# A change to a kernel

A Trainium2 kernel in Tile for eight cores. Each change is traced through the code before it is run; then its result is given, and at the end why.

## The inputs

From the reference program:

~~~python
kernel_name = 'mk_metaformer_d1_conv_nhwc384_1a5eb8'
_drawn_inputs = setup_float32
def setup_float32(seed: int = 0):
    np.random.seed(seed)
    _w = jnp.asarray
    def _rec_inputs():
        import jax
        import jax.numpy as jnp
        _gk = jax.random.key(0)
        x = -0.0005963 + 1.001 * jax.random.normal(jax.random.fold_in(_gk, 1), (8, 32, 32, 384), jnp.float32)
        return x
    x = _rec_inputs()
    def _L0_conv_setup():
        import jax, jax.numpy as jnp
        import numpy as np
        B, H, W, DIM = (8, 32, 32, 384)
        HEAD_DIM = 32
        NUM_HEADS = DIM // HEAD_DIM
        ATTN_DIM = NUM_HEADS * HEAD_DIM
        GP_NUM = 20
        key = jax.random.key(0)
        k1, k2, k3, k4 = jax.random.split(key, 4)
        x = jax.random.normal(k1, (B, H, W, DIM), dtype=jnp.float32)
        W_qkv = jax.random.normal(k2, (DIM, 3 * ATTN_DIM), dtype=jnp.float32) * DIM ** (-0.5)
        gp_w = jax.random.normal(k3, (GP_NUM, DIM), dtype=jnp.float32) * DIM ** (-0.5)
        t_param = jnp.ones((1,), dtype=jnp.float32)
        W_proj = jax.random.normal(k4, (ATTN_DIM, DIM), dtype=jnp.float32) * ATTN_DIM ** (-0.5)
        return {'x': x, 'W_qkv': W_qkv, 'gp_w': gp_w, 't_param': t_param, 'W_proj': W_proj}
    _L0_conv_all = _L0_conv_setup()
    _L0_conv_in = {k: v for k, v in _L0_conv_all.items() if k in ('W_qkv', 'gp_w', 't_param', 'W_proj', )}
    del _L0_conv_all
    def _L0_ffn_setup():
        import jax, jax.numpy as jnp
        import numpy as np
        D_MODEL = 384
        D_FF = 1536
        key = jax.random.key(0)
        k_x, k1, k2, k3, k4 = jax.random.split(key, 5)
        std = 0.02
        return {'x': jax.random.normal(k_x, (16, 2048, D_MODEL), dtype=jnp.float32), 'c_fc_1': std * jax.random.normal(k1, (1536, 32), dtype=jnp.float32), 'c_fc_2': std * jax.random.normal(k2, (1, 12), dtype=jnp.float32), 'c_proj_1': std * jax.random.normal(k3, (32, 1536), dtype=jnp.float32), 'c_proj_2': std * jax.random.normal(k4, (12, 1), dtype=jnp.float32)}
    _L0_ffn_all = _L0_ffn_setup()
    _L0_ffn_in = {k: v for k, v in _L0_ffn_all.items() if k in ('c_fc_1', 'c_fc_2', 'c_proj_1', 'c_proj_2', )}
    del _L0_ffn_all
    return {
        "x": x,
        "L0_conv_W_qkv": _L0_conv_in["W_qkv"],
        "L0_conv_gp_w": _L0_conv_in["gp_w"],
        "L0_conv_t_param": _L0_conv_in["t_param"],
        "L0_conv_W_proj": _L0_conv_in["W_proj"],
        "L0_ffn_c_fc_1": _L0_ffn_in["c_fc_1"],
        "L0_ffn_c_fc_2": _L0_ffn_in["c_fc_2"],
        "L0_ffn_c_proj_1": _L0_ffn_in["c_proj_1"],
        "L0_ffn_c_proj_2": _L0_ffn_in["c_proj_2"],
    }
def setup_float32(seed=0):
    import zlib
    import numpy as np
    out = dict(_drawn_inputs(seed))
    spreads = {}
    factors = {'L0_conv_gp_w': 8.0,
     'L0_ffn_c_fc_1': 8.0,
     'L0_ffn_c_fc_2': 8.0,
     'L0_ffn_c_proj_1': 8.0,
     'L0_ffn_c_proj_2': 8.0}
    for name, (base, spread) in spreads.items():
        noise = np.random.default_rng([zlib.crc32(name.encode()), seed]).standard_normal(out[name].shape)
        drawn = base * np.exp(spread * noise) if base else spread * noise
        out[name] = jnp.asarray(drawn.astype(out[name].dtype))
    for name, factor in factors.items():
        out[name] = (out[name] * factor).astype(out[name].dtype)
    return out
def setup_inputs():
    return {k: jnp.asarray(v).astype(jnp.bfloat16) for k, v in setup_float32(0).items()}
~~~

## The kernel

This version passes the check below.

~~~python
from concourse import mybir
from concourse.masks import make_identity
from concourse.replica_groups import get_cc_xor_peer_info
BF = mybir.dt.bfloat16
F32 = mybir.dt.float32
AF = mybir.ActivationFunctionType
ALU = mybir.AluOpType
AX = mybir.AxisListType
NH = 12
NT = 8
GP = 20
SCALE = 32.0 ** -0.5
LEAD0 = 12
LEAD = 16
RAMP = (6, 14, 22, 30)
EARLY = 8
SEQ = [0, 2, 1, 3, 4, 6, 5, 7, 8, 10, 9, 11]
NDUP = 5
NWARM = 20
PERM = [0, 2, 4, 6, 1, 3, 5, 7]
CHUNKS = [[0], [1], [2, 3], [4, 5], [6, 7]]
def input_shard_spec():
    return {"x": (("core_a", "core_b", "hbm"), None, None, None)}
def kernel(tc, ins, outs):
    nc = tc.nc
    x = ins["x"]
    out = outs[0]
    with tc.sbuf_pool(name="sb", bufs=1) as sb, tc.psum_pool(name="ps", bufs=2) as ps, \
            tc.sbuf_pool(name="wk", bufs=2) as wk:
        epool_cm = tc.sbuf_pool(name="ep", bufs=1)
        ep = epool_cm.__enter__()
        def pst(tag, dt=F32):
            n = 1024 if tag == "g" else 512
            return ps.tile([128, n if dt == F32 else 2 * n], dt, name="ps_" + tag, tag=tag,
                           bufs={"s": 3, "g": 2, "z": 1}[tag])
        xsb = sb.tile([128, NT, 416], BF, name="xsb")
        xv = x[0].rearrange("h w c -> (h w) c").rearrange("(t p) c -> p t c", p=128)
        tp = sb.tile([128, 1], BF, name="tp")
        wx = sb.tile([128, 3, 1184], BF, name="wx")
        gpin = sb.tile([GP, NH, 32], BF, name="gpin")
        wpx = sb.tile([128, 4, 416], BF, name="wpx")
        wpn = sb.tile([128, 3, 416], BF, name="wpn")
        f1 = sb.tile([128, 12, 32], BF, name="f1")
        p1 = sb.tile([32, 1536], BF, name="p1")
        c2 = sb.tile([32, 12], BF, name="c2")
        c2p = sb.tile([128, 12], BF, name="c2p")
        ms = tc.manual_schedule()
        ms.__enter__()
        nc.sync.dma_start(out=xsb[:, 0:2, 0:384], in_=xv[:, 0:2, :])
        nc.scalar.dma_start(out=xsb[:, 2:4, 0:384], in_=xv[:, 2:4, :])
        nc.sync.dma_start(out=xsb[:, 4:6, 0:384], in_=xv[:, 4:6, :])
        nc.scalar.dma_start(out=xsb[:, 6:8, 0:384], in_=xv[:, 6:8, :])
        nc.gpsimd.dma_start(out=tp[:], in_=ins["L0_conv_t_param"][:].unsqueeze(0).broadcast_to([128, 1]))
        nc.scalar.dma_start(out=gpin[:], in_=ins["L0_conv_gp_w"][:, :].flatten().rearrange("(h g d) -> g h d", h=NH, g=GP))
        nc.scalar.dma_start(out=c2[:], in_=ins["L0_ffn_c_fc_2"][:, :].broadcast_to([32, 12]))
        nc.sync.dma_start(out=wx[:, :, 0:1152], in_=ins["L0_conv_W_qkv"].rearrange("(k p) c -> p k c", p=128))
        nc.sync.dma_start(out=c2p[:], in_=ins["L0_ffn_c_proj_2"].rearrange("e o -> o e").broadcast_to([128, 12]))
        nc.sync.dma_start(out=wpn[:, :, 0:384], in_=ins["L0_conv_W_proj"].rearrange("(k p) c -> p k c", p=128))
        def late_loads():
            for q in range(4):
                nc.sync.dma_start(out=wpx[32 * q:32 * q + 32, :, 0:384],
                                  in_=ins["L0_conv_W_proj"][256:384, :].rearrange("(h d) c -> d h c", d=32))
            nc.sync.dma_start(out=f1[:], in_=ins["L0_ffn_c_fc_1"].rearrange("(i p) j -> p i j", p=128))
            nc.sync.dma_start(out=p1[:], in_=ins["L0_ffn_c_proj_1"][:, :])
        ident = sb.tile([128, 128], BF, name="ident")
        make_identity(nc, ident[:])
        mhalf = sb.tile([128, 4], F32, name="mhalf")
        nc.gpsimd.memset(mhalf[:], -0.5)
        mone = sb.tile([128, 4], F32, name="mone")
        nc.gpsimd.memset(mone[:], -1.0)
        ones = sb.tile([128, 32], BF, name="ones")
        nc.vector.memset(ones[:], 1.0)
        bd = sb.tile([128, 3, 4, GP], BF, name="bd")
        nc.vector.memset(bd[:], 0.0)
        gwt = sb.tile([128, NT, NH, 32], BF, name="gwt")
        nc.gpsimd.memset(gwt[:, :, :, GP:32], 0.0)
        gwzt = ep.tile([128, 2, 2, NT, 64], BF, name="gwzt")
        nc.vector.memset(gwzt[:], 0.0)
        epst = sb.tile([128, 1], F32, name="epst")
        nc.vector.memset(epst[:], 1e-6)
        tf = sb.tile([128, 4], F32, name="tf")
        rt = sb.tile([128, 1], F32, name="rt")
        dummy = sb.tile([128, 1], F32, name="dummy")
        nc.scalar.activation(tf[:, 0:1], tp[:], AF.Abs)
        nc.scalar.activation(tf[:, 1:2], tf[:, 0:1], AF.Exp, scale=-1.0)
        nc.scalar.activation(tf[:, 1:2], tf[:, 1:2], AF.Ln, bias=1.0)
        nc.scalar.activation(tf[:, 2:3], tp[:], AF.Relu)
        wz = ep.tile([128, 512], BF, name="wz")
        nc.vector.memset(wz[:], 0.0)
        pw = pst("g")
        def warm(n):
            for i in range(n):
                nc.tensor.matmul(pw[:, 0:512], lhsT=wz[:, 0:128], rhs=wz[:], start=True, stop=True)
        warm(NWARM)
        K1 = sb.tile([32, 32, 12], BF, name="K1")
        K2 = sb.tile([128, 32, 12], BF, name="K2")
        cs = sb.tile([32, 1], F32, name="cs")
        BDP = {}
        def make_bd(part):
            if part == 0:
                pg = BDP["p"] = pst("z", BF)
                for Q in range(3):
                    nc.tensor.transpose(pg[:, Q * 32:Q * 32 + GP],
                                        gpin[:, 4 * Q:4 * Q + 4, :].rearrange("g h d -> g (h d)"), ident[0:GP, 0:GP])
                return
            pg = BDP["p"]
            for j in range(4):
                r = slice(32 * j, 32 * j + 32)
                nc.vector.tensor_copy(bd[r, :, j, :], pg[r, 0:96].rearrange("p (q g) -> p q g", q=3)[:, :, 0:GP])
        def make_m():
            nc.vector.reduce_sum(cs[:], c2[:], axis=AX.X)
            nc.vector.tensor_scalar(cs[:], cs[:], 1.0 / 384.0, None, ALU.mult)
            nc.vector.tensor_scalar(K1[:], K1[:], cs[:], None, ALU.subtract)
            pm = pst("z", BF)
            for kc in range(3):
                nc.tensor.transpose(pm[:, kc * 32:kc * 32 + 32],
                                    K1[:].rearrange("p j e -> p (j e)")[:, kc * 128:kc * 128 + 128], ident[0:32, 0:32])
            nc.vector.tensor_copy(wx[:, :, 1152:1184], pm[:, 0:96].rearrange("p (k j) -> p k j", k=3))
        mv = sb.tile([128, NT, 2], F32, name="mv")
        rstd = sb.tile([128, NT], F32, name="rstd")
        std = sb.tile([128, NT], F32, name="std")
        xh = sb.tile([128, NT, 384], BF, name="xh")
        xT = sb.tile([128, 3, 1024], BF, name="xT")
        pT = [pst("s", BF) for _ in range(3)]
        def l_stats(t):
            st = wk.tile([128, 6], F32, name="st", bufs=8)
            nc.vector.bn_stats(st[:], xsb[:, t, 0:384])
            return st
        def l_norm(t):
            nc.vector.tensor_scalar(xh[:, t, :], xsb[:, t, 0:384], mv[:, t, 0:1], rstd[:, t:t + 1], ALU.subtract, ALU.mult)
            for kc in range(3):
                nc.tensor.transpose(pT[kc][:, t * 128:(t + 1) * 128], xh[:, t, kc * 128:(kc + 1) * 128], ident[:])
        def l_rstd(a):
            nc.gpsimd.tensor_scalar(rstd[:, a], mv[:, a, 1], 1e-6, None, ALU.add)
            nc.gpsimd.tensor_tensor(rstd[:, a], rstd[:, a], mhalf[:, 0:4], ALU.pow)
        make_bd(0)
        sts = [l_stats(t) for t in range(4)]
        for t in range(4):
            nc.vector.bn_aggr(mv[:, t, :], sts[t][:])
        l_rstd(slice(0, 4))
        sts = [l_stats(t) for t in range(4, 8)]
        for t in range(4):
            nc.vector.bn_aggr(mv[:, 4 + t, :], sts[t][:])
        l_rstd(slice(4, 8))
        nc.gpsimd.affine_select(out=K1[:], in_=c2[:].unsqueeze(1).to_broadcast([32, 32, 12]), pattern=[[-1, 32], [0, 12]],
                                compare_op=ALU.is_equal, fill=0.0, base=0, channel_multiplier=1)
        for t in range(4):
            l_norm(t)
        make_bd(1)
        for t in range(4, 8):
            l_norm(t)
        warm(5)
        nc.scalar.activation(dummy[:], tf[:, 2:3], AF.Exp, scale=-1.0)
        nc.vector.tensor_copy(xT[:, 0, :], pT[0][:])
        nc.scalar.copy(xT[:, 1, :], pT[1][:])
        nc.vector.tensor_copy(xT[:, 2, :], pT[2][:])
        qkT = sb.tile([128, 3328], F32, name="qkT", tag="big", bufs=1)
        qkv_ = qkT[:].bitcast(BF)[:, 0:6144].rearrange("p (q w n) -> p q w n", q=3, w=2)
        qkR = ep.tile([128, 3, 2, 1024], BF, name="qkR")
        def rot_qk(Q):
            for a, b in ((0, 64), (64, 0)):
                nc.sync.dma_start(out=qkR[a:a + 64, Q, :, :], in_=qkv_[b:b + 64, Q, :, :])
        def qk_half(Q, w, half, tag, eng, p=None, po=0):
            if p is None:
                p = pst(tag)
            for kc in range(3):
                nc.tensor.matmul(p[:, po:po + 512], lhsT=wx[:, kc, w * 384 + Q * 128:w * 384 + Q * 128 + 128],
                                 rhs=xT[:, kc, half * 512:half * 512 + 512], start=(kc == 0), stop=(kc == 2))
            d = qkv_[:, Q, w, half * 512:half * 512 + 512]
            if eng == "a":
                nc.scalar.copy(d, p[:, po:po + 512])
            elif eng == "v":
                nc.vector.tensor_copy(d, p[:, po:po + 512])
        def qk_chunk(Q, w, c8):
            p = pst("s")
            for kc in range(3):
                nc.tensor.matmul(p[:, 0:128], lhsT=wx[:, kc, w * 384 + Q * 128:w * 384 + Q * 128 + 128],
                                 rhs=xT[:, kc, c8 * 128:c8 * 128 + 128], start=(kc == 0), stop=(kc == 2))
            nc.scalar.copy(qkv_[:, Q, w, c8 * 128:c8 * 128 + 128], p[:, 0:128])
        E = {}
        Z = {}
        GT = {}
        GZ = {}
        D = {}
        PVP = {}
        VV = {}
        rz = sb.tile([128, NH, NT], F32, name="rz")
        gwT = sb.tile([128, 3, 1024], BF, name="gwT")
        gwR = ep.tile([128, 3, 1024], BF, name="gwR")
        vsb = sb.tile([128, NT, 384], BF, name="vsb")
        outT = sb.tile([128, NH, 256], BF, name="outT")
        def s_half(h, mt, half):
            Q, j = divmod(SEQ[h], 4)
            src = qkv_
            if half == 0:
                E[h, mt] = ep.tile([128, 1024], BF, name="E", tag="E", bufs=29)
            elif h > 0 or mt >= NDUP:
                j = (j + 2) % 4
                src = qkR
            r = slice(32 * j, 32 * j + 32)
            p = pst("s")
            nc.tensor.matmul(p[:], lhsT=src[r, Q, 1, mt * 128:mt * 128 + 128],
                             rhs=src[r, Q, 0, half * 512:half * 512 + 512], start=True, stop=True)
            nc.scalar.activation(E[h, mt][:, half * 512:half * 512 + 512], p[:], AF.Exp, scale=SCALE)
        ZP = {}
        def zp_bank(w):
            if w not in ZP:
                ZP[w] = pst("z")
            return ZP[w]
        FRESH = {}
        def fresh(w):
            f = FRESH.setdefault(w, True)
            FRESH[w] = False
            return f
        def z_part(h, mt):
            z = zp_bank(h - 2)
            st = fresh(h - 2)
            for nt in range(NT):
                nc.tensor.matmul(z[:, 256 + nt * 32:288 + nt * 32], lhsT=E[h, mt][:, nt * 128:nt * 128 + 128], rhs=ones[:],
                                 start=(st and nt == 0), stop=(mt == NT - 1), skip_group_check=True)
        def gz_buf(h):
            return gwzt[:, SEQ[h] % 2, (h // 4 * 2 + h % 2) % 2]
        def z_rec(h):
            nc.vector.reciprocal(rz[:, h, :], zp_bank(h - 2)[:, 256:512].rearrange("p (t c) -> p t c", c=32)[:, :, 0])
            o = 32 * (SEQ[h] % 2)
            nc.gpsimd.tensor_tensor(gz_buf(h)[:, :, o:o + GP], gwt[:, :, SEQ[h], 0:GP],
                                    rz[:, h, :].unsqueeze(2).to_broadcast([128, NT, GP]), ALU.mult)
        def z_tr(h):
            p = pst("s", BF)
            hi = SEQ[h] % 4 // 2
            for u in range(4):
                for half in range(2):
                    r = 64 * ((hi + half) % 2)
                    nc.tensor.transpose(p[r:r + 64, u * 128:u * 128 + 128], gz_buf(h)[:, 4 * half + u, :], ident[:],
                                        tile_position=(0, r))
            GT[h] = ep.tile([128, 512], BF, name="gzT", bufs=2)
            nc.scalar.copy(GT[h][:], p[:, 0:512])
        def g_half(h, mt, half):
            Q, j = divmod(SEQ[h], 4)
            src = gwT
            if half == 0:
                GZ[h, mt] = pst("g")
            else:
                j = (j + 2) % 4
                src = gwR
            r = slice(32 * j, 32 * j + 32)
            nc.tensor.matmul(GZ[h, mt][:, half * 512:half * 512 + 512], lhsT=src[r, Q, mt * 128:mt * 128 + 128],
                             rhs=GT[h][r, :], start=True, stop=True)
        def ttr(h, mt):
            if mt == 0:
                D[h] = wk.tile([128, NT], F32, name="D", bufs=3)
            e = E[h, mt]
            nc.vector.tensor_tensor_reduce(out=e[:], in0=GZ[h, mt][:], in1=e[:], scale=1.0, scalar=1e-8, op0=ALU.mult,
                                           op1=ALU.add, accum_out=D[h][:, mt:mt + 1])
        def vprep(h, a, b):
            rd = wk.tile([128, NT], F32, name="rd", bufs=3)
            n = b - a
            nc.gpsimd.tensor_tensor(rd[:, 0:n], D[h][:, a:b], mone[:, 0:n], ALU.pow)
            vv = wk.tile([128, 4, 32], BF, name="vv", bufs=3)
            nc.gpsimd.tensor_tensor(vv[:, 0:n, :], vsb[:, a:b, 32 * SEQ[h]:32 * SEQ[h] + 32],
                                    rd[:, 0:n].unsqueeze(2).to_broadcast([128, n, 32]), ALU.mult)
            for m in range(a, b):
                VV[h, m] = vv[:, m - a, :]
        def pv(h, mt):
            z = zp_bank(h)
            st = fresh(h)
            for q in range(4):
                nc.tensor.matmul(z[32 * q:32 * q + 32, 0:256], lhsT=VV[h, mt],
                                 rhs=E[h, mt][:, q * 256:q * 256 + 256], start=st, stop=(mt == NT - 1),
                                 tile_position=(0, 32 * q), skip_group_check=True)
        def pv_evac(h):
            nc.scalar.copy(outT[:, SEQ[h], :], zp_bank(h)[:, 0:256])
        LGE = {}
        def lg_part(Q, half, p=None, po=0):
            if p is None:
                p = pst("s")
            for u in range(4):
                t = 4 * half + u
                nc.tensor.matmul(p[:, po + u * 80:po + u * 80 + 80], lhsT=qkv_[:, Q, 0, t * 128:t * 128 + 128],
                                 rhs=bd[:, Q, :, :].rearrange("p j g -> p (j g)"), start=True, stop=True,
                                 skip_group_check=True)
            lg = wk.tile([128, 16, GP], BF, name="lge")
            nc.scalar.activation(lg[:].rearrange("p a g -> p (a g)"), p[:, po:po + 320], AF.Exp, scale=rt[:])
            LGE[Q, half] = lg
        gsum = sb.tile([128, 3, 2, 16], F32, name="gsum")
        def lg_norm(Q, half):
            lg = LGE[Q, half]
            s = gsum[:, Q, half, :]
            nc.vector.reduce_sum(s, lg[:], axis=AX.X)
            nc.vector.reciprocal(s, s)
            nc.gpsimd.tensor_tensor(gwt[:, 4 * half:4 * half + 4, 4 * Q:4 * Q + 4, 0:GP],
                                    lg[:].rearrange("p (t j) g -> p t j g", t=4),
                                    s.rearrange("p (t j) -> p t j", t=4).unsqueeze(3).to_broadcast([128, 4, 4, GP]), ALU.mult)
        def lg_tr(Q, eng):
            p = pst("s", BF)
            for t in range(NT):
                nc.tensor.transpose(p[:, t * 128:t * 128 + 128],
                                    gwt[:, t, 4 * Q:4 * Q + 4, :].rearrange("p j g -> p (j g)"), ident[:])
            if eng == "a":
                nc.scalar.copy(gwT[:, Q, :], p[:])
            else:
                nc.vector.tensor_copy(gwT[:, Q, :], p[:])
            for a, b in ((0, 64), (64, 0)):
                nc.sync.dma_start(out=gwR[a:a + 64, Q, :], in_=gwT[b:b + 64, Q, :])
        make_m()
        pq = pst("g")
        pk = pst("g")
        qk_half(0, 0, 0, None, "a", pq, 0)
        qk_half(0, 1, 0, None, "v", pk, 0)
        qk_half(0, 0, 1, None, "a", pq, 512)
        qk_half(0, 1, 1, None, "v", pk, 512)
        rot_qk(0)
        late_loads()
        nc.vector.tensor_tensor(tf[:, 1:2], tf[:, 1:2], tf[:, 2:3], ALU.add)
        nc.vector.reciprocal(rt[:], tf[:, 1:2])
        nc.vector.scalar_tensor_tensor(std[:], mv[:, :, 1], 1e-6, rstd[:], ALU.add, ALU.mult)
        def f_v(t2):
            p = pst("g")
            for u in range(2):
                t = 2 * t2 + u
                for kc in range(3):
                    nc.tensor.matmul(p[:, u * 512:u * 512 + 416], lhsT=xT[:, kc, t * 128:t * 128 + 128],
                                     rhs=wx[:, kc, 768:1184], start=(kc == 0), stop=(kc == 2))
            pv3 = p[:].rearrange("p (u c) -> p u c", u=2)
            nc.vector.tensor_copy(vsb[:, 2 * t2:2 * t2 + 2, :], pv3[:, :, 0:384])
            for u in range(2):
                t = 2 * t2 + u
                nc.vector.tensor_scalar(xsb[:, t, 384:416], pv3[:, u, 384:416], std[:, t:t + 1], None, ALU.mult)
        def f_lg():
            p = pst("g")
            for half in range(2):
                lg_part(0, half, p, 512 * half)
        def f_qk(Q, w):
            p = pst("g")
            qk_half(Q, w, 0, None, None, p, 0)
            qk_half(Q, w, 1, None, None, p, 512)
            nc.vector.tensor_copy(qkv_[:, Q, w, :], p[:])
        fill = {0: [(f_lg,)], 1: [(lg_norm, 0, 0), (f_v, 0)], 2: [(lg_norm, 0, 1), (f_v, 1)], 4: [(lg_tr, 0, "v")], 5: [(f_v, 2)],
                6: [(f_v, 3)], 9: [(z_rec, 0)], 11: [(z_tr, 0)]}
        for e in range(LEAD0):
            s_half(*divmod(e, NT), 0)
            s_half(*divmod(e, NT), 1)
            if e >= 2 and e - 2 < NT:
                z_part(0, e - 2)
            for f, *ar in fill.get(e, []):
                f(*ar)
        f1T = sb.tile([64, 6, 128], BF, name="f1T")
        p1T = sb.tile([128, 12, 32], BF, name="p1T")
        WPT = wk.tile([128, 3, 384], BF, name="wpT", bufs=1)
        def x_f1():
            p = pst("s", BF)
            for k in range(6):
                nc.tensor.transpose(p[0:64, k * 128:k * 128 + 128], f1[:, 2 * k:2 * k + 2, :].rearrange("p i j -> p (i j)"),
                                    ident[:])
            nc.scalar.copy(f1T[:].rearrange("p k i -> p (k i)"), p[0:64, 0:768])
        def x_p1():
            p = pst("s", BF)
            for i in range(12):
                nc.tensor.transpose(p[:, i * 32:i * 32 + 32], p1[:, i * 128:i * 128 + 128], ident[0:32, 0:32])
            nc.scalar.copy(p1T[:].rearrange("p i j -> p (i j)"), p[:, 0:384])
        def x_wpt(kc):
            p = pst("s", BF)
            for Q in range(3):
                nc.tensor.transpose(p[:, Q * 128:Q * 128 + 128], wpn[:, Q, kc * 128:kc * 128 + 128], ident[:])
            nc.scalar.copy(WPT[:, kc, :], p[:, 0:384])
        def x_wpm():
            p = pst("s")
            for Q in range(2):
                for kc in range(3):
                    nc.tensor.matmul(p[:, Q * 32:Q * 32 + 32], lhsT=WPT[:, kc, 128 * Q:128 * Q + 128], rhs=wx[:, kc, 1152:1184],
                                     start=(Q == 0 and kc == 0), stop=(kc == 2), skip_group_check=True)
            for h in range(4):
                for kc in range(3):
                    for q in range(4):
                        nc.tensor.matmul(p[32 * q:32 * q + 32, 64 + h * 32:96 + h * 32],
                                         lhsT=WPT[:, kc, 256 + 32 * h:288 + 32 * h], rhs=wx[:, kc, 1152:1184],
                                         start=False, stop=(kc == 2), tile_position=(0, 32 * q), skip_group_check=True)
            nc.scalar.copy(wpn[:, 0:2, 384:416], p[:, 0:64].rearrange("p (h j) -> p h j", h=2))
            nc.scalar.copy(wpx[:, :, 384:416], p[:, 64:192].rearrange("p (h j) -> p h j", h=4))
        def x_k2():
            for r in range(4):
                rr = slice(32 * r, 32 * r + 32)
                nc.gpsimd.affine_select(out=K2[rr], in_=c2p[rr].unsqueeze(1).to_broadcast([32, 32, 12]),
                                        pattern=[[-1, 32], [0, 12]], compare_op=ALU.is_equal, fill=0.0, base=0,
                                        channel_multiplier=1)
        t32 = {}
        def x_gelu_table():
            nc.scalar.activation(dummy[:], tf[:, 2:3], AF.Gelu)
        outN = sb.tile([128, 2, 4, 256], BF, name="outN")
        PA = {}
        def x_nat(h):
            Q, j = divmod(SEQ[h], 4)
            for q in range(4):
                nc.sync.dma_start(out=outN[32 * j:32 * j + 32, Q, q, :], in_=outT[32 * q:32 * q + 32, SEQ[h], :])
        def x_proj(t):
            if not t32:
                t32["t"] = sb.tile([128, 3328], F32, name="t32", tag="big", bufs=1)
            p = pst("s")
            for Q in range(2):
                nc.tensor.matmul(p[:, 0:416], lhsT=outN[:, Q, t // 2, (t % 2) * 128:(t % 2) * 128 + 128],
                                 rhs=wpn[:, Q, :], start=(Q == 0), stop=False, skip_group_check=True)
            nc.tensor.matmul(p[:, 0:416], lhsT=ident[:], rhs=xsb[:, t, :], start=False, stop=True, skip_group_check=True)
            nc.scalar.copy(t32["t"][:, t * 416:t * 416 + 416], p[:, 0:416])
        extras = {}
        def add(s, f, *a):
            extras.setdefault(s, []).append((f, a))
        for w in range(2):
            for c8 in range(8):
                add(8 * w + c8, qk_chunk, 1, w, c8)
                add(24 + 8 * w + c8, qk_chunk, 2, w, c8)
        add(15, rot_qk, 1)
        add(17, lg_part, 1, 0)
        add(19, lg_part, 1, 1)
        add(20, lg_norm, 1, 0)
        add(21, lg_norm, 1, 1)
        add(24, lg_tr, 1, "v")
        add(39, rot_qk, 2)
        add(41, lg_part, 2, 0)
        add(43, lg_part, 2, 1)
        add(44, lg_norm, 2, 0)
        add(45, lg_norm, 2, 1)
        add(49, lg_tr, 2, "v")
        add(47, x_k2)
        add(52, x_f1)
        add(54, x_p1)
        add(57, x_wpt, 0)
        add(59, x_wpt, 1)
        add(61, x_wpt, 2)
        add(65, x_wpm)
        add(84, x_gelu_table)
        for t in range(8):
            add(87 + t, x_proj, t)
        NS = NH * NT
        emitted = LEAD0
        zdone = NT - 1
        later = {}
        pvq = {}
        win = {"w": -1, "open": 0, "z": [(1, m) for m in range(NT) if 8 + m > zdone], "p": []}
        def at(s, f, *a):
            later.setdefault(s, []).append((f, a))
        def run(fl):
            for f, a in fl:
                f(*a)
        def window(s):
            w = win["w"]
            if w >= NH or s < win["open"]:
                return
            zav = [u for u in win["z"] if 8 * u[0] + u[1] <= emitted - 3 or emitted == NS]
            pav = [u for u in win["p"] if pvq.get(u, 1000) <= s]
            rem = len(win["z"]) + len(win["p"])
            left = max(1, 8 * w + 10 - s + 1)
            n = max(2, -(-rem // left)) if w < NH - 1 else 4
            if w < 0:
                n = 3
            first, second = (zav, pav) if len(win["z"]) >= len(win["p"]) else (pav, zav)
            if len(first) < 2 <= len(second):
                first, second = second, first
            take = (first + second)[:n]
            for u in [u for u in take if u in zav]:
                z_part(*u)
                win["z"].remove(u)
            for u in [u for u in take if u in pav]:
                pv(*u)
                win["p"].remove(u)
            if not win["z"] and not win["p"]:
                if w >= 0:
                    pv_evac(w)
                    if w < 8:
                        at(s + 1, x_nat, w)
                if w + 2 < NH:
                    at(s + 1, z_rec, w + 2)
                    at(s + 2, z_tr, w + 2)
                win["w"] = w = w + 1
                win["open"] = s + 2 if w < NH - 1 else s + 1
                win["z"] = [(w + 2, m) for m in range(NT)] if w + 2 < NH else []
                win["p"] = [(w, m) for m in range(NT)] if w < NH else []
        if True:
            for s in range(NS + 6):
                if s >= NS and win["w"] >= NH:
                    break
                want = min(NS, LEAD0 + s + 1 + sum(s >= r for r in RAMP))
                es = list(range(emitted, want))
                emitted = max(emitted, want)
                ev = later.pop(s, [])
                if s < NS:
                    h, mt = divmod(s, NT)
                    for half in range(2):
                        g_half(h, mt, half)
                for e in es:
                    for half in range(2):
                        s_half(*divmod(e, NT), half)
                run([x for x in ev if x[0] is z_rec])
                if s < NS:
                    ttr(h, mt)
                    if mt % 2 == 1:
                        vprep(h, mt - 1, mt + 1)
                        for m in (mt - 1, mt):
                            pvq[h, m] = s + (3 if s < NS - 3 else 2)
                window(s)
                run([x for x in ev if x[0] is not z_rec])
                run(extras.pop(s, []))
        assert not later and not extras, (later, extras)
        epool_cm.__exit__(None, None, None)
        tl = tc.sbuf_pool(name="tl", bufs=1)
        tl_ = tl.__enter__()
        tt = t32["t"]
        mv2 = sb.tile([128, NT, 2], F32, name="mv2")
        rs2 = sb.tile([128, NT], F32, name="rs2")
        yb = sb.tile([128, NT, 2, 32], BF, name="yb")
        yT = sb.tile([64, 1024], BF, name="yT")
        zT = sb.tile([128, 1024], BF, name="zT")
        osb = xh
        outg = tl_.tile([128, 8, NT, 384], BF, name="outg")
        PP = {}
        def t_proj(c2_):
            ks = (2 * c2_, 2 * c2_ + 1)
            if c2_ < 2:
                p = pst("g")
                bank = [p[:, 0:416], p[:, 512:928]]
            else:
                bank = [pst("s")[:, 0:416], pst("s" if c2_ == 2 else "z")[:, 0:416]]
            for h in range(EARLY, NH):
                for k, bk in zip(ks, bank):
                    t = PERM[k]
                    q = t // 2
                    nc.tensor.matmul(bk, lhsT=outT[32 * q:32 * q + 32, SEQ[h], (t % 2) * 128:(t % 2) * 128 + 128],
                                     rhs=wpx[32 * q:32 * q + 32, SEQ[h] - 8, :], start=(h == EARLY), stop=(h == NH - 1),
                                     skip_group_check=True)
            for k, bk in zip(ks, bank):
                PP[k] = bk
        def tvw(k):
            t = PERM[k]
            return tt[:, t * 416:t * 416 + 416]
        def t_add(k):
            nc.vector.tensor_tensor(tvw(k), PP[k], tvw(k), ALU.add)
        def t_stat(ks):
            for k in ks:
                st = wk.tile([128, 6], F32, name="st", bufs=8)
                nc.vector.bn_stats(st[:], tvw(k)[:, 0:384])
                nc.vector.bn_aggr(mv2[:, k, :], st[:])
            a = slice(ks[0], ks[-1] + 1)
            nc.gpsimd.tensor_scalar(rs2[:, a], mv2[:, a, 1], 1e-5, None, ALU.add)
            nc.gpsimd.tensor_tensor(rs2[:, a], rs2[:, a], mhalf[:, 0:len(ks)], ALU.pow)
        def t_y(ks):
            py = pst("g", BF)
            n = len(ks) * 128
            for i, k in enumerate(ks):
                nc.vector.tensor_scalar(yb[:, k, :, :], tvw(k)[:, 384:416].unsqueeze(1).to_broadcast([128, 2, 32]),
                                        rs2[:, k:k + 1], None, ALU.mult)
                nc.tensor.transpose(py[0:64, i * 128:i * 128 + 128], yb[:, k, :, :].rearrange("p r j -> p (r j)"), ident[:])
            nc.vector.tensor_copy(yT[:, ks[0] * 128:ks[0] * 128 + n], py[0:64, 0:n])
        def t_ffn(ks):
            n = len(ks) * 128
            cc_ = slice(ks[0] * 128, ks[0] * 128 + n)
            nb = 3 if len(ks) == 1 else 2
            pz = pst("s")
            cnt = 0
            for u in range(6 // nb):
                p = pst("g")
                for b in range(nb):
                    for r in range(2):
                        nc.tensor.matmul(p[:, r * 512 + b * n:r * 512 + b * n + n],
                                         lhsT=f1T[32 * r:32 * r + 32, nb * u + b, :], rhs=yT[32 * r:32 * r + 32, cc_],
                                         start=True, stop=True, skip_group_check=True)
                hT = wk.tile([128, 2, 512], BF, name="hT", bufs=3)
                nc.scalar.activation(hT[:, :, 0:nb * n], p[:].rearrange("p (r x) -> p r x", r=2)[:, :, 0:nb * n], AF.Gelu)
                for b in range(nb):
                    for r in range(2):
                        w = cnt % 4
                        nc.tensor.matmul(pz[32 * w:32 * w + 32, 0:n], lhsT=p1T[:, 2 * (nb * u + b) + r, :],
                                         rhs=hT[:, r, b * n:b * n + n], start=(cnt < 4), stop=(cnt >= 8),
                                         tile_position=(0, 32 * w), skip_group_check=True)
                        cnt += 1
            nc.scalar.copy(zT[:, cc_], pz[:, 0:n])
            for k in ks:
                po = pst("s")
                nc.tensor.matmul(po[:, 0:384], lhsT=zT[:, k * 128:k * 128 + 128], rhs=K2[:].rearrange("p j e -> p (j e)"),
                                 start=True, stop=True)
                nc.vector.tensor_tensor(osb[:, k, :], po[:, 0:384], tvw(k)[:, 0:384], ALU.add)
        t_proj(0)
        t_proj(1)
        t_add(0)
        t_stat([0])
        t_add(1)
        t_stat([1])
        t_y([0])
        t_add(2)
        t_add(3)
        t_proj(2)
        t_proj(3)
        t_y([1])
        t_stat([2, 3])
        t_add(4)
        t_add(5)
        t_add(6)
        t_add(7)
        t_ffn([0])
        t_y([2, 3])
        t_stat([4, 5])
        t_ffn([1])
        t_y([4, 5])
        t_stat([6, 7])
        t_ffn([2, 3])
        t_y([6, 7])
        t_ffn([4, 5])
        t_ffn([6, 7])
        ms.__exit__(None, None, None)
        ov = out.rearrange("b h w c -> b (h w) c").rearrange("b (q two p) c -> b p two q c", p=128, two=2)
        def oview(r, ks):
            return ov[r, :, ks[0] // 4, ks[0] % 4:ks[0] % 4 + len(ks), :]
        with tc.collective(replica_groups=[list(range(8))], shared_outs=[outg[:]], sems=len(CHUNKS)) as cc:
            for arm in tc.SwitchCoreId([mybir.EngineType.Pool, mybir.EngineType.SP]):
                rank = arm.logical % 8
                if rank == 0:
                    cc.wait_entry_barrier(synchronizes=[])
                    for c, ks in enumerate(CHUNKS):
                        ts = slice(ks[0], ks[-1] + 1)
                        inc = 0
                        for r in range(1, 8):
                            me = get_cc_xor_peer_info(arm.logical ^ r, r, node_id_4=arm.node_id_4)
                            inc += bin(me.peer_dma_mask).count("1")
                        cc.wait_inc(cc.sems[c], inc, acquire=[outg[:, r, ts, :] for r in range(1, 8)])
                        nc.sync.dma_start(out=oview(0, ks), in_=osb[:, ts, :])
                        for r in range(1, 8):
                            nc.sync.dma_start(out=oview(r, ks), in_=outg[:, r, ts, :])
                else:
                    peer = get_cc_xor_peer_info(arm.logical, rank, node_id_4=arm.node_id_4)
                    for c, ks in enumerate(CHUNKS):
                        ts = slice(ks[0], ks[-1] + 1)
                        cc.remote_dma(outg[:, rank, ts, :], osb[:, ts, :], remote_sem=cc.sems[c], pid=peer.peer_pid,
                                      routing_id=peer.peer_routing_id, dma_engine_mask=peer.peer_dma_mask)
        tl.__exit__(None, None, None)
~~~

## The check

Each version is built for the chip and then run in the instruction-level simulator with its race detector on. The run must end, and the outputs must be finite and agree with the reference within bounds. A version can fail by a data race, a semaphore race, a deadlock, NaN or inf, wrong values, a read of memory that it has not written, or a refusal by the build. The simulator fills memory that was never written with NaN and refuses most reads of bytes that still belong to an earlier tile. Tile gives a tile its slot at its first write; tiles of one tag take their slots in the order in which the code first writes them, while other ready work may be reordered; a deadlock over slots is found when the kernel is built.

## Change 1, to the kernel above

~~~diff
--- before.py
+++ after.py
@@ -542,38 +542,46 @@
             nc.gpsimd.tensor_scalar(rs2[:, a], mv2[:, a, 1], 1e-5, None, ALU.add)
             nc.gpsimd.tensor_tensor(rs2[:, a], rs2[:, a], mhalf[:, 0:len(ks)], ALU.pow)
         def t_y(ks):
-            py = pst("g", BF)
+            py = pst("g" if ks == [1] else "s", BF)
             n = len(ks) * 128
             for i, k in enumerate(ks):
                 nc.vector.tensor_scalar(yb[:, k, :, :], tvw(k)[:, 384:416].unsqueeze(1).to_broadcast([128, 2, 32]),
                                         rs2[:, k:k + 1], None, ALU.mult)
                 nc.tensor.transpose(py[0:64, i * 128:i * 128 + 128], yb[:, k, :, :].rearrange("p r j -> p (r j)"), ident[:])
             nc.vector.tensor_copy(yT[:, ks[0] * 128:ks[0] * 128 + n], py[0:64, 0:n])
-        def t_ffn(ks):
+        FP = {}
+        def f_first(ks, u):
             n = len(ks) * 128
             cc_ = slice(ks[0] * 128, ks[0] * 128 + n)
             nb = 3 if len(ks) == 1 else 2
-            pz = pst("s")
-            cnt = 0
-            for u in range(6 // nb):
-                p = pst("g")
-                for b in range(nb):
-                    for r in range(2):
-                        nc.tensor.matmul(p[:, r * 512 + b * n:r * 512 + b * n + n],
-                                         lhsT=f1T[32 * r:32 * r + 32, nb * u + b, :], rhs=yT[32 * r:32 * r + 32, cc_],
-                                         start=True, stop=True, skip_group_check=True)
-                hT = wk.tile([128, 2, 512], BF, name="hT", bufs=3)
-                nc.scalar.activation(hT[:, :, 0:nb * n], p[:].rearrange("p (r x) -> p r x", r=2)[:, :, 0:nb * n], AF.Gelu)
-                for b in range(nb):
-                    for r in range(2):
-                        w = cnt % 4
-                        nc.tensor.matmul(pz[32 * w:32 * w + 32, 0:n], lhsT=p1T[:, 2 * (nb * u + b) + r, :],
-                                         rhs=hT[:, r, b * n:b * n + n], start=(cnt < 4), stop=(cnt >= 8),
-                                         tile_position=(0, 32 * w), skip_group_check=True)
-                        cnt += 1
-            nc.scalar.copy(zT[:, cc_], pz[:, 0:n])
+            p = pst("g")
+            for b in range(nb):
+                for r in range(2):
+                    nc.tensor.matmul(p[:, r * 512 + b * n:r * 512 + b * n + n],
+                                     lhsT=f1T[32 * r:32 * r + 32, nb * u + b, :], rhs=yT[32 * r:32 * r + 32, cc_],
+                                     start=True, stop=True, skip_group_check=True)
+            hT = wk.tile([128, 2, 512], BF, name="hT", bufs=3)
+            nc.scalar.activation(hT[:, :, 0:nb * n], p[:].rearrange("p (r x) -> p r x", r=2)[:, :, 0:nb * n], AF.Gelu)
+            FP[ks[0], u] = hT
+        def f_second(ks, u):
+            n = len(ks) * 128
+            nb = 3 if len(ks) == 1 else 2
+            hT = FP.pop((ks[0], u))
+            if u == 0:
+                FP[ks[0]] = pst("s")
+            pz = FP[ks[0]]
+            for b in range(nb):
+                for r in range(2):
+                    cnt = 2 * (nb * u + b) + r
+                    w = cnt % 4
+                    nc.tensor.matmul(pz[32 * w:32 * w + 32, 0:n], lhsT=p1T[:, cnt, :],
+                                     rhs=hT[:, r, b * n:b * n + n], start=(cnt < 4), stop=(cnt >= 8),
+                                     tile_position=(0, 32 * w), skip_group_check=True)
+        def f_out(ks):
+            n = len(ks) * 128
+            nc.vector.tensor_copy(zT[:, ks[0] * 128:ks[0] * 128 + n], FP[ks[0]][:, 0:n])
             for k in ks:
-                po = pst("s")
+                po = pst("z" if k % 2 else "s")
                 nc.tensor.matmul(po[:, 0:384], lhsT=zT[:, k * 128:k * 128 + 128], rhs=K2[:].rearrange("p j e -> p (j e)"),
                                  start=True, stop=True)
                 nc.vector.tensor_tensor(osb[:, k, :], po[:, 0:384], tvw(k)[:, 0:384], ALU.add)
@@ -584,26 +592,32 @@
         t_add(1)
         t_stat([1])
         t_y([0])
+        t_proj(2)
+        t_proj(3)
         t_add(2)
         t_add(3)
-        t_proj(2)
-        t_proj(3)
+        t_stat([2, 3])
         t_y([1])
-        t_stat([2, 3])
         t_add(4)
         t_add(5)
         t_add(6)
         t_add(7)
-        t_ffn([0])
+        t_stat([4, 5])
         t_y([2, 3])
-        t_stat([4, 5])
-        t_ffn([1])
+        t_stat([6, 7])
         t_y([4, 5])
-        t_stat([6, 7])
-        t_ffn([2, 3])
-        t_y([6, 7])
-        t_ffn([4, 5])
-        t_ffn([6, 7])
+        units = [(ks, u) for ks in CHUNKS for u in range(2 if len(ks) == 1 else 3)]
+        for i, (ks, u) in enumerate(units):
+            f_first(ks, u)
+            if i:
+                pk_, pu = units[i - 1]
+                f_second(pk_, pu)
+                if pk_ is not ks:
+                    f_out(pk_)
+                    if pk_ == [0]:
+                        t_y([6, 7])
+        f_second(*units[-1])
+        f_out(units[-1][0])
         ms.__exit__(None, None, None)
         ov = out.rearrange("b h w c -> b (h w) c").rearrange("b (q two p) c -> b p two q c", p=128, two=2)
         def oview(r, ks):
~~~

### Trace

1. The hunks, in order.
 - `t_y`: the tag of `py` goes from `g` to `s`, except for `[1]`, which stays on `g`.
 - `t_ffn` splits into `f_first` (g tile, Gelu, `hT`), `f_second` (`pz` on s, accumulation) and `f_out` (`zT`, `po`, `osb`). The handles go through the dict `FP`.
 - In `f_out` the `zT` evacuation moves from ScalarE to VectorE, and `po` for odd k moves to tag `z`.
 - The call order changes: `t_proj(2)` and `t_proj(3)` come before `t_add(2)`, and the stats and `t_y` come earlier.
 - A 13-unit loop runs the second half one unit behind, with `t_y([6,7])` after `f_out([0])`.

2. Space. PSUM tags are s=3 tiles of one bank, g=2 of two banks, z=1, so 3+4+1 = 8 banks. The change adds no buffer and no new tag. `hT` keeps 3 buffers under the same name. SBUF is unchanged.

3. `t_y` on `s`. A BF tile of tag s has 2*512 = 1024 columns of 2 bytes, one bank. The widest use is `py[0:64, 0:256]`. The transposes write runs of 128 elements at even offsets, aligned to words. VectorE reads bf16 from PSUM, which the Trainium skill's PSUM page permits at element alignment. `ks == [1]` compares values, and the call passes `[1]`, so that call alone takes g.

4. Does the s tag block in the projection phase? First writes on s run y0, k=4, k=5 (`t_proj(2)`), k=6 (`t_proj(3)`). `bank = [pst("s")..., pst("s" if c2_ == 2 else "z")...]` gives k=7 tag z.
 - Three slots hold y0, k4 and k5. The fourth, k6, needs the y0 slot.
 - y0 is released by `nc.vector.tensor_copy(yT[:, ...], py[0:64, 0:n])` in `t_y([0])`, issued on VectorE before `t_add(2)`. It waits only on the y0 transpose, which precedes `t_proj(2)` on TensorE.
 - That transpose needs `yb`, which needs `rs2[:, 0:1]` from GpSimd, fed by `t_stat([0])`, and also the `t_add(0)` result. Those need only `t_proj(0)`.
 - The x_proj tiles that held s before are released by ScalarE copies issued earlier. The z tile before k=7 is window 11's bank, released by `pv_evac`, which the projection needs anyway through `outT`.
 So no cycle forms.

5. The g tag. First writes are A (`t_proj(0)`), B (`t_proj(1)`), C (`t_y([1])`), then the `f_first` tiles. A is freed by `t_add(0)` and `t_add(1)`, and B by `t_add(2)` and `t_add(3)`. Both precede `t_y([1])` on VectorE. C is freed by its own yT copy. `f_first([0],0)` and `f_first([0],1)` then find two slots. The third g tile, at i=2, waits for the Gelu of unit 0, whose inputs are issued at i=0. Clear.

6. After the projections. `t_add(4)` to `t_add(6)` free the three s tiles and `t_add(7)` frees z, all before `t_y([2,3])` asks for s. `t_add(k)` reads `PP[k]`; `PP[4..7]` are set by `t_proj(2)` and `t_proj(3)`, now earlier still.
 - `t_stat([4,5])` follows `t_add(5)` and precedes `t_y([4,5])`.
 - `t_stat([6,7])` follows `t_add(7)` and precedes `t_y([6,7])`.
 Every `rs2` column is thus written before it is read.

7. Loop by hand. Units are ([0],0),([0],1),([1],0),([1],1), then three each for the pairs: 4+9 = 13.
 - i=0: `f_first([0],0)` stores `FP[0,0]`.
 - i=1: `f_first([0],1)`; `f_second([0],0)` pops (0,0) and allocates `FP[0]` on s. `pk_ is not ks` is false because both are the same list object from CHUNKS.
 - i=2: `f_first([1],0)`; `f_second([0],1)`; the lists differ, so `f_out([0])` and then `t_y([6,7])` run.
 - i=4: `f_first([2,3],0)`, `f_second([1],1)`, `f_out([1])`.
 - i=7: `f_out([2,3])`. i=10: `f_first([6,7],0)`, then `f_out([4,5])`.
 - After the loop: `f_second([6,7],2)`, `f_out([6,7])`.
 Tuple keys (k,u) and integer keys k do not clash. `yT` columns 768:1024 are written at i=2 and first read at i=10. Columns 256:768 are written before the loop.

8. Accumulation in `pz`. `cnt = 2 * (nb * u + b) + r` gives 0..11 once per chunk: nb=3, u=0 gives 0..5 and u=1 gives 6..11; nb=2 gives 0..3, 4..7, 8..11. The old p1T index was the same expression. Starts at cnt 0..3 hit quadrants 0..3 once each, and each quadrant gets two more adds.
 - Could an interposed matmul clear those bits? Between the halves of one chunk TensorE issues `f_first` into g banks and, at a chunk boundary, `po` or y tiles. The boundary work comes after the finished pz and before the next one begins. On trn2 a `first_mm` clears only its own bank, and pz has its own. Sums stay correct.

9. Row tiles. `f_first` uses row groups 0 and 32 but writes `r * 512`, one bank each. `t_proj` pairs use different q (k=4,5: q 0,1; k=6,7: q 2,3) in separate banks. The s bank of k6 was y0's, with a VectorE read between the writes. `f_second` uses full rows with column tiles, which may share a bank. The PSUM page's row-tile collision does not arise.

10. s and z in the loop. s order is y23, y45, pz0, po0, y67, pz1, pz2, po2, pz4, po4, pz6, po6.
 - pz0 takes a slot freed by an earlier VectorE read. po0 needs y23, freed by its yT copy; y67 needs y45, likewise.
 - pz1 needs pz0, freed by the `zT` copy, issued in `f_out([0])`. pz2 (i=5) needs po0, freed by the osb add. pz4 (i=8) needs pz1, freed at i=4.
 - z: k7, po1, po3, po5, po7, each freed by the preceding add.
 All releases are issued before the request.

11. Could the delayed pipeline make an engine cycle? TensorE `f_second(i-1)` waits on Gelu i-1, whose matmuls came before. VectorE's zT copy waits on that `f_second`. TensorE `po` waits on the zT copy. VectorE's osb add waits on `po`; yb of [6,7] follows, then TensorE's transposes. Each wait points backward. The hT write at unit i needs the slot of i-3, read by `f_second(i-3)`, issued in iteration i-2. At most two or three are live. No deadlock.

12. The evacuation. `tensor_copy(zT..., FP[...])` has an fp32 PSUM source and a bf16 SBUF destination, legal on VectorE. pz columns 0:n are written in all four quadrants, so no unwritten PSUM is read. `po` on z is F32 with 384 columns, under 512. The `osb` add has one PSUM input and one SBUF input, also legal. `K2` and `p1T` are written in the extras at steps 47 and 54.

13. Output. `f_out` fills osb chunks in CHUNKS order, and each k is written once. The collective's remote DMAs and waits are untouched; their reads of `osb[:, ts, :]` depend on the same VectorE writes. No semaphore count changes.

14. Weighing. Nothing found fails. The riskiest new access is the fourth s tile, `t_proj(3)`, taking y0's bank. It closes on `nc.vector.tensor_copy(yT[:, ks[0] * 128:...], py[0:64, 0:n])`, issued earlier and depending only on earlier work. The forecast is that the version passes.

Verdict before the run: it passes the check (chance of passing: 93 in 100).

### Result

The version passed the check.

## Why change 1 passed

A near version deadlocked:

~~~text
concourse.bass_interp.DeadlockException: Deadlock detected!
Tile ps_s_3454 (needed by I-3456, InstMatmult from kernel.py::550) is waiting for a slot of tag 's' of pool 'ps' (bufs=3); all of that tag's slots are held by ps_s_3424, ps_s_3425, ps_s_3434.
If the tiles on a line above must be live at the same time, raise bufs= for their tag or give some of them another tag.
Core 0, ins I-3457, InstTensorCopy from kernel.py::551 deadlocked waiting for instruction I-3456, InstMatmult from kernel.py::550 to complete in instruction I-3457
[cut]
~~~

From that version to this one:

~~~diff
--- before.py
+++ after.py
@@ -543,5 +543,5 @@
             nc.gpsimd.tensor_tensor(rs2[:, a], rs2[:, a], mhalf[:, 0:len(ks)], ALU.pow)
         def t_y(ks):
-            py = pst("s", BF)
+            py = pst("g" if ks == [1] else "s", BF)
             n = len(ks) * 128
             for i, k in enumerate(ks):
~~~

The fragile place is `t_y([1])`, called after `t_proj(2)` and `t_proj(3)` but before `t_add(4)`. Tag `s` has three slots, and the two projections hold all of them: k=4 and k=5, then k=6 (k=7 is on `z`). Only `t_add(4)` to `t_add(6)` release them, on VectorE, after the `yT` copy of `t_y([1])`.

In the near version `py = pst("s", BF)` made that transpose wait for an `s` slot. The copy waits for the transpose, and the adds that would free the slots stand behind the copy on VectorE. The message fits: I-3456 (the transpose, an InstMatmult) needs ps_s_3454, all slots are held by ps_s_3424, ps_s_3425 and ps_s_3434 (k=4, 5 and 6: the eight numbers between 3425 and 3434 are the eight matmuls of `t_proj(2)`), and I-3457, the copy, waits for I-3456.

`pst("g" if ks == [1] else "s", BF)` sends this tile to `g`. Its slot there comes from `t_proj(0)`, released by `t_add(0)` and `t_add(1)`, issued earlier on VectorE. The deciding rule, that a slot's release must not stand behind its waiter on an engine whose written order `tc.manual_schedule()` fixes, comes from the code and the message. Before the change every `t_y` used `g`, and `t_y([1])` likewise stood between the projections and `t_add(4)`.

The trace in hindsight. The forecast was right. Step 5 decided it: A is freed by `t_add(0)` and `t_add(1)` before `t_y([1])` asks for `g`. Step 14 ranked the fourth `s` tile, k=6, as riskiest; the near run shows that the sharper place was y1's tag, which the trace closed in step 5 without testing `s`.

Step 4 is false in "Those need only `t_proj(0)`": `t_add(0)` also reads `tvw(0)`, written by `x_proj(0)`; that work is issued earlier, so the conclusion stands. Step 1 is too broad in "the stats and `t_y` come earlier": `t_y([0])` keeps its place and `t_y([1])` now comes after `t_stat([2, 3])` instead of before it; nothing in the forecast rests on this. The recounted slots, 13 units, 12 accumulations and p1T indices hold. The result settles steps 4, 10 and 11 on slot cycles in the build and simulator; a chip was not run.

To carry over. When a PSUM tile moves to another tag or calls are reordered, list the tag's live tiles at that call and check that their releasing reads are issued before, not behind, the instruction that waits on the new tile in the same in-order queue.
